# A change to a kernel

A Trainium2 kernel in raw Bass. Each change is traced through the code before it is run; then its result is given, and at the end why.

## The inputs

From the reference program:

~~~python
kernel_name = 'mk_seq_preln_d1_jaxref_r8_c625b3'
~~~

The reference program's inputs, by name, type and shape:

~~~text
L0_attn_x: float32 [4, 1024, 256]
L0_attn_Wqa: float32 [256, 64]
L0_attn_Wqb: float32 [64, 3072]
L0_attn_Wkva: float32 [256, 128]
L0_attn_Wkvb: float32 [64, 4096]
L0_attn_Wout: float32 [2048, 256]
L0_ffn_gate_w: float32 [64, 256]
L0_ffn_mask_up_w: float32 [8, 256, 8]
L0_ffn_gate_proj_w: float32 [8, 176, 256]
L0_ffn_up_proj_w: float32 [8, 176, 256]
L0_ffn_down_proj_w: float32 [8, 256, 176]
L0_ffn_inv_map: int32 [8, 8]
~~~

## The kernel

This version passes the check below. Parts that the changes do not touch are left out, as marked.

~~~python
import numpy as np
import concourse.bass as bass
from concourse import mybir
from contextlib import ExitStack
F32 = mybir.dt.float32
F32R = mybir.dt.float32r
BF16 = mybir.dt.bfloat16
I32 = mybir.dt.int32
ALU = mybir.AluOpType
ACT = mybir.ActivationFunctionType
AX = mybir.AxisListType
B, N, D = 4, 1024, 256
H, NOPE, VD, ROPE = 16, 128, 128, 64
QH = NOPE + ROPE
RANK = 64
P = 128
KC = D // P
# ... lines 18 to 22 left out
G, GS, I, E, TOPK = 8, 8, 176, 64, 8
GI = G * I
MC = GI // P
GU = 2 * I
GB = 2 * P
QC = 512
NC2 = N // QC
PW = [[(4 * c + j + 1) * P for j in range(4)] for c in range(NC2)]
# ... lines 31 to 38 left out
def mm(nc, out, lhsT, rhs, start, stop):
    return nc.tensor.matmul(out, lhsT, rhs, start=start, stop=stop, skip_group_check=True)
# ... lines 41 to 49 left out
def attention_prepare(nc, t, ins):
    with ExitStack() as ctx:
        def sb(name, shape, dt=F32):
            return ctx.enter_context(nc.sbuf_tensor(name, shape, dt))
        def sem(name):
            return ctx.enter_context(nc.semaphore(name))
# ... lines 56 to 125 left out
        HEADS = list(range(4, H)) + [0, 1, 2, 3]
# ... lines 127 to 151 left out
        COUNT = {}
# ... lines 153 to 159 left out
        def before(b, n=1):
# ... lines 161 to 184 left out
        def _(sp):
# ... lines 186 to 192 left out
            def load_in():
                sp.dma_start(raw_in[:], ins["W_in"]).then_inc(in_loaded, 16)
            def load_tables():
                sp.dma_start(t.cosT[:], ins["cos"]).then_inc(tables_loaded, 16)
                sp.dma_start(t.sinT[:], ins["sin"]).then_inc(tables_loaded, 16)
            def load_rope():
                sp.dma_start(raw_pe[:], ins["Wqb_rope"]).then_inc(rope_loaded, 16)
            def load_heads(n):
                sp.dma_start(heads[:, 4 * n:4 * n + 4, :], ins["heads"][:, 4 * n:4 * n + 4, :]).then_inc(heads_loaded[n], 16)
# ... lines 202 to 219 left out
            sp.dma_start(t.ident[:], ins["ident"]).then_inc(ident_loaded, 16)
# ... lines 221 to 285 left out
        def _(act):
# ... lines 287 to 321 left out
            def products_high(x):
                i = x[1]
                h, at = HEADS[i], bank(PR(i))
                r, lat = 64 * (h % 2), slice(P * (h % 2) + 64, P * (h % 2) + 128)
                act.wait_ge(*done(PR(i)))
                nc.scalar.mul(wq_of(h)[:, 0, lat], ps[:, at, 0:RANK], SCALE)
                return nc.scalar.copy(t.w2h[r:r + 64, h // 2, :], ps[r:r + 64, at, RANK:RANK + D])
            def rope_high(x):
                act.wait_ge(rope_loaded, 16)
                for to, pairs in WQ_PARTS:
                    for a in range(2):
                        last = nc.scalar.mul(rope_of(to, a, 0), raw_pe[:, pairs, a], SCALE)
# ... lines 334 to 340 left out
        def _(dve):
# ... lines 342 to 353 left out
            def input_low(x):
                _, b, k, g = x
                to = (slice(None), turn(b) % 2, k, slice(g * QC, (g + 1) * QC))
                dve.wait_ge(*done(XH(b, k, g)))
                return nc.vector.tensor_tensor(xTl[to], ps[:, bank(TX(b, k, g)), :], xTh[to].bitcast(F32), ALU.subtract)
            def query_low(x):
                _, b, c = x
                cols = slice(c * QC, (c + 1) * QC)
# ... lines 362 to 364 left out
            def key_rotated(x):
# ... lines 366 to 371 left out
                return nc.vector.tensor_tensor(rot1[:, c, :], ps[:, bank(PJ(b, c, "k")), :],
                                               t.cosT[:, c * QC:(c + 1) * QC], ALU.mult)
            def key_turned(x):
# ... lines 375 to 379 left out
                return nc.vector.tensor_tensor(rot2[:, c, :], ps[64:128, bank(PJ(b, c, "q")), :],
                                               t.sinT[:, c * QC:(c + 1) * QC], ALU.mult)
            def products_low(x):
                i = x[1]
                h, at = HEADS[i], bank(PR(i))
                r, lat = 64 * (h % 2), slice(P * (h % 2) + 64, P * (h % 2) + 128)
                dve.wait_ge(*done(PH(i)))
                nc.vector.scalar_tensor_tensor(out=wq_of(h)[:, 1, lat], in0=ps[:, at, 0:RANK], scalar=float(SCALE),
                                               in1=wq_of(h)[:, 0, lat].bitcast(F32), op0=ALU.mult, op1=ALU.subtract)
                return nc.vector.tensor_tensor(t.w2l[r:r + 64, h // 2, :], ps[r:r + 64, at, RANK:RANK + D],
                                               t.w2h[r:r + 64, h // 2, :].bitcast(F32), ALU.subtract)
            def rope_low(x):
                dve.wait_ge(*done(RH()))
                for to, pairs in WQ_PARTS:
                    for a in range(2):
                        last = nc.vector.scalar_tensor_tensor(out=rope_of(to, a, 1), in0=raw_pe[:, pairs, a],
                                                              scalar=float(SCALE), in1=rope_of(to, a, 0).bitcast(F32),
                                                              op0=ALU.mult, op1=ALU.subtract)
# ... lines 398 to 404 left out
        def _(pool):
            def scale(x):
                _, b, g = x
                n, at = COUNT[x], (slice(None), b % 2, slice(4 * g, 4 * g + 4))
                pool.wait_ge(*done(ST(b, g)))
                nc.gpsimd.tensor_scalar(vareps[at], aggr[at][:, :, 1], EPS, None, ALU.add).then_inc(epsilon, 1)
                nc.gpsimd.tensor_scalar(nmean[at], aggr[at][:, :, 0], -1.0, None, ALU.mult)
                pool.wait_ge(epsilon, n)
                nc.gpsimd.tensor_tensor(rstd[at], vareps[at], minus_half[:], ALU.pow).then_inc(root, 1)
                pool.wait_ge(root, n)
                return nc.gpsimd.tensor_tensor(shift[at], nmean[at], rstd[at], ALU.mult)
            def key_sum(x):
# ... lines 417 to 419 left out
                return nc.gpsimd.tensor_tensor(rot1[0:64, c, :], rot1[0:64, c, :], rot2[:, c, :], ALU.add)
            def key_low(x):
                _, b, c = x
                cols = slice(c * QC, (c + 1) * QC)
# ... lines 424 to 426 left out
            job = {"scale_ready": scale, "k_added": key_sum, "k_low": key_low}
# ... lines 428 to 430 left out
HT, HN = NT // 2, N // 2
WORDS = [5 * KC * GB, 6 * KC * GB]
PIECES = [[(a, min(a + (1024 if a < 2048 else 512), w)) for a in (0, 1024, 2048, 2560) if a < w] for w in WORDS]
FIRST_QUAD, SECOND_QUAD = (0, 2, 1), (1, 0, 2, 3)
MIXED = {4: [(0, slice(0, 48), P), (1, slice(48, 96), P), (2, slice(96, P), P)],
         5: [(2, slice(0, 16), 160), (3, slice(16, 64), P), (4, slice(64, 112), P), (5, slice(112, P), P)],
         10: [(5, slice(0, 32), 144), (6, slice(32, 80), P), (7, slice(80, P), P)]}
MEMBERS = [MIXED.get(m, [(m if m < 4 else m - 2, slice(0, P), 0)]) for m in range(MC)]
SOFT = [[(0, m)] for m in range(5)] + [[(0, 5), (1, 5)]] + [[(1, m)] for m in range(5)]
# ... lines 440 to 446 stand in the diff
    t.hl_sign, t.eid = sb("hl_sign", [P, 2]), sb("eid", [P, 2])
    t.inv_raw = sb("inv_raw", [P, t.words * E], I32)
    t.inv_f, t.inv_n, t.onehot = sb("inv_f", [P, E]), sb("inv_n", [P, E]), sb("onehot", [P, 2, E])
    t.x2 = [sb("x2_0", [P, HT, D])]
    t.stats, t.aggr, t.rstd = sb("f_stats", [P, HT, 6]), sb("f_aggr", [P, HT, 2]), sb("f_rstd", [P, HT])
    t.vareps, t.minus_half = sb("f_vareps", [P, HT]), sb("minus_half", [P, HT])
    t.r1, t.r8, t.top = sb("r1", [P, HT]), sb("r8", [P, HT * G]), sb("top", [P, HT, 8])
    t.wselT, t.soft_h = sb("wselT", [P, 2, P]), sb("soft_h", [P, HT * G, GS], F32R)
    t.mass, t.massT = sb("mass", [P, 2, G * HT]), sb("mass_turned", [P, G * HT])
# ... lines 456 to 458 left out
    t.xn_first, t.xn_others = t.early_xn.rearrange("p (t d) -> p t d", d=D), t.cosT[:].rearrange("p (t d) -> p t d", d=D)
# ... lines 460 to 466 left out
    t.xn_ready, t.xT_ps, t.xT_h, t.xT_l = sem("f_xn_ready"), sem("f_xT_ps"), sem("f_xT_h"), sem("f_xT_l")
    t.lg_ps, t.lg_sub, t.lg_exp, t.w_sel = sem("logits_ps"), sem("logits_shifted"), sem("logits_exp"), sem("w_selected")
    t.wT_ps, t.wT_sb = sem("wselT_ps"), sem("wselT_sb")
    t.fl_ps, t.fl_sub, t.fl_exp = sem("flat_ps"), sem("flat_shifted"), sem("flat_exp")
    t.soft_rdy, t.sT_ps, t.sT_rdy = sem("soft_ready"), sem("sT_ps"), sem("sT_ready")
# ... lines 472 to 478 stand in the diff
    with ExitStack() as ctx:
        def sb(name, shape, dt=F32):
            return ctx.enter_context(nc.sbuf_tensor(name, shape, dt))
        t.wth, t.wtl = [], []
        t.x2.append(sb("x2_1", [P, HT, D]))
        t.mu4 = sb("mu4", [P, KC, G, 4 * GS])
        for q in range(2):
# ... lines 486 to 492 stand in the diff
    return slice(H % 2 * HN, (H % 2 + 1) * HN)
def load_experts(nc, t, ins, q, pieces):
    for (a, b), raw in list(zip(PIECES[q], t.raw[q]))[pieces]:
        nc.sync.dma_start(raw, ins["gate_up"][:, q * WORDS[0] + a:q * WORDS[0] + b]).then_inc(t.gu_loaded[q], 16)
def columns(w, m, k, u):
    first = ((m % 5 if m < 10 else 5) * KC + k) * GB + u * P
    return w[m // 5 if m < 10 else 1][:, first:first + P]
def both_columns(w, m, k, rows):
# ... lines 501 to 541 stand in the diff
    for a in range(4):
        nc.sync.dma_start(to[a], t.massT[32 * a:32 * a + 32, :]).then_inc(t.mass_kept, 16)
def first_quad_high(nc, t, n):
    (a, b), raw = PIECES[0][n], t.raw[0][n]
    nc.scalar.wait_ge(t.gu_loaded[0], 16 * len(PIECES[0]))
    nc.scalar.copy(t.wth[0][:, a:b], raw).then_inc(t.first_high, 1)
def first_quad_low(nc, t, n):
    (a, b), raw = PIECES[0][n], t.raw[0][n]
    nc.vector.wait_ge(t.first_high, FIRST_QUAD.index(n) + 1)
    nc.vector.tensor_tensor(t.wtl[0][:, a:b], raw, t.wth[0][:, a:b].bitcast(F32), ALU.subtract).then_inc(t.first_low, 1)
def load_router(nc, t, ins):
    nc.sync.dma_start(t.x2[0][:], t.x2_dram.rearrange("b (t p) d -> b p t d", p=P)[0][:, 0:HT, :])\
        .then_inc(t.x2_loaded[0], 16)
    nc.sync.dma_start(t.gw_raw[:], ins["gate_w"]).then_inc(t.r_loaded, 16)
    nc.sync.dma_start(t.hl_sign[:], ins["hl_sign"]).then_inc(t.r_loaded, 16)
    nc.sync.dma_start(t.eid[:], ins["eid"]).then_inc(t.r_loaded, 16)
    nc.sync.dma_start(t.inv_raw[:], ins["inv_map"].partition_broadcast(P)).then_inc(t.r_loaded, 16)
# ... lines 559 to 564 left out
def router_tensor(nc, t, H, part, bank):
    pe = nc.tensor
    if part in (0, 1):
        k, xn = part, t.xn_others if H else t.xn_first
        if k == 0:
            pe.wait_ge(t.xn_ready, HT * (H + 1))
            if H >= 1:
                pe.wait_ge(t.sT_rdy, 2 * H)
        elif H >= 1:
            pe.wait_ge(t.xT_l, 2 * H + 1)
        for i in range(HT):
            last = pe.transpose(bank[:, i * P:(i + 1) * P], xn[:, i, k * P:(k + 1) * P], t.ident[:])
        last.then_inc(t.xT_ps, 1)
    elif part == 2:
        pe.wait_ge(t.xT_l, 2 * H + 2)
        if H == 0:
            pe.wait_ge(t.gw_l, 1)
        for i in range(HT):
            tok = slice(H % 2 * HN + i * P, H % 2 * HN + (i + 1) * P)
            for k in range(KC):
                mm(nc, bank[:, 2 * i * E:2 * (i + 1) * E], t.xTh[:, k, tok],
                   t.gw[:, k].rearrange("p a e -> p (a e)"), k == 0, False)
                last = mm(nc, bank[:, 2 * i * E:(2 * i + 1) * E], t.xTl[:, k, tok], t.gw[:, k, 0], False, k == KC - 1)
        last.then_inc(t.lg_ps, 1)
    elif part == 3:
        pe.wait_ge(t.w_sel, H + 1)
        for i in range(HT // 2):
            last = pe.transpose(bank[:, i * P:(i + 1) * P], t.wsel[:, 2 * i:2 * i + 2, :].rearrange("p t e -> p (t e)"),
                                t.ident[:])
        last.then_inc(t.wT_ps, 1)
    elif part == 4:
        pe.wait_ge(t.wT_sb, H + 1)
        for i in range(HT):
            last = mm(nc, bank[:, i * E:(i + 1) * E], t.wselT[:, i // 2, :], t.onehot[:, i % 2, :], True, True)
        last.then_inc(t.fl_ps, 1)
    else:
        q = part - 5
        if q == 0:
            pe.wait_ge(t.soft_rdy, 4 * H + 4)
        else:
            pe.wait_ge(t.sT_rdy, 2 * H + 1)
        for i in range(HT):
            src = t.sst[:, i * G + 4 * q:i * G + 4 * q + 4, :].rearrange("p g s -> p (g s)")
            last = pe.transpose(bank[:, i * P:(i + 1) * P], src, t.ident[:])
        last.then_inc(t.sT_ps, 1)
def router_scalar(nc, t, H, part, bank):
    act = nc.scalar
    if part in (0, 1):
        act.wait_ge(t.xT_ps, 2 * H + part + 1)
        act.copy(t.xTh[:, part, half_cols(H)], bank).then_inc(t.xT_h, 1)
    elif part == 2:
        act.wait_ge(t.lg_sub, H + 1)
        act.activation(t.sc, t.lg, ACT.Exp).then_inc(t.lg_exp, 1)
    elif part == 3:
        act.wait_ge(t.wT_ps, H + 1)
        act.copy(t.wselT[:].rearrange("p a n -> p (a n)"), bank[:, 0:HT // 2 * P]).then_inc(t.wT_sb, 1)
    elif part == 4:
        act.wait_ge(t.fl_sub, H + 1)
        act.activation(t.sc, t.lg, ACT.Exp).then_inc(t.fl_exp, 1)
    else:
        act.wait_ge(t.sT_ps, 2 * H + part - 4)
        act.copy(t.sT[:, part - 5, half_cols(H)], bank).then_inc(t.sT_rdy, 1)
def router_vector(nc, t, H, part, bank):
# ... lines 628 to 645 left out
    elif part in (1, 2):
# ... lines 647 to 671 left out
    elif part == 6:
# ... lines 673 to 677 left out
        if H > 0:
            dve.wait_ge(t.mass_kept, 64 * H)
        dve.transpose(t.massT[:], t.mass[:, H % 2]).then_inc(t.mass_turned, 1)
# ... lines 681 to 685 left out
    else:
# ... lines 687 to 693 left out
        dve.tensor_copy(t.sst.rearrange("p m (r h s) -> p m r h s", r=2, h=2)[:, :, :, 0, :],
                        t.soft_h[:].bitcast(F32).unsqueeze(2).to_broadcast([P, HT * G, 2, GS])).then_inc(t.soft_rdy, 1)
# ... lines 696 to 710 left out
def router_root(nc, t, H):
    pool = nc.gpsimd
    pool.wait_ge(t.st2, HT * (H + 1))
    pool.tensor_scalar(t.vareps[:], t.aggr[:, :, 1], EPS, None, ALU.add).then_inc(t.ve, 1)
    pool.wait_ge(t.ve, H + 1)
    pool.tensor_tensor(t.rstd[:], t.vareps[:], t.minus_half[:], ALU.pow).then_inc(t.rs, 1)
def router_norm(nc, t, H, i):
    nc.gpsimd.wait_ge(t.rs, H + 1)
    to = t.xn_others if H else t.xn_first
    nc.gpsimd.tensor_scalar(to[:, i, :], t.x2[H % 3][:, i, :], t.aggr[:, i, 0:1], t.rstd[:, i:i + 1], ALU.subtract,
                            ALU.mult).then_inc(t.xn_ready, 1)
def attention(nc, t, ins):
    with ExitStack() as ctx:
        def sb(name, shape, dt=F32):
            return ctx.enter_context(nc.sbuf_tensor(name, shape, dt))
        def sem(name):
            return ctx.enter_context(nc.semaphore(name))
# ... lines 728 to 884 left out
        COUNT, KINDS = {}, {}
# ... lines 886 to 922 left out
        def place(c, j):
# ... lines 924 to 926 left out
        def rotate(eng, x, r):
# ... lines 928 to 930 left out
            eng.wait_ge(q_swapped[k], 32 * ((count(of("raw", x), r) + 1) // 2))
            eng.tensor_tensor(rot2[:, k, :], rot2[:, k, :], t.sinT[:, cols], ALU.mult).then_inc(q_turned, 1)
            eng.tensor_tensor(rot1[0:64, k, :], rot1[0:64, k, :], t.cosT[0:64, cols], ALU.mult).then_inc(q_turned, 1)
            eng.wait_ge(q_turned, 2 * n)
            eng.tensor_tensor(rot1[0:64, k, :], rot1[0:64, k, :], rot2[:, k, :], ALU.add).then_inc(q_add, 1)
        def query_low(eng, x, r):
            _, c, a = x
            cols = slice(c * QC, (c + 1) * QC)
# ... lines 939 to 945 left out
        def _(sp):
# ... lines 947 to 953 left out
            def spread_inverses(x, r):
                c, pair = x[1], r + age(x)
                sp.wait_ge(l_kept[c], KEPT * (pair + 1))
                for a in range(2):
                    row = t.l_dram[c, 4 * a:4 * a + 4].rearrange("m p -> (m p)")
                    sp.dma_start(linv_b[64 * a:64 * a + 64, c, :], row.partition_broadcast(64)).then_inc(l_sb[c], 16)
            def swap(x, r):
                k = rot_slot(x, r)
                sp.wait_ge(q_raw, count(of("raw", x), r))
# ... lines 963 to 970 left out
            def load_keys(b, n, half):
                keys, cols = (t.kTh, t.kTl, t.xq)[n], slice(half * QC, (half + 1) * QC)
# ... lines 973 to 977 left out
            def load_acc(b, n):
                tiles = slice(2 * n, 2 * n + 2)
                sp.dma_start(acc[:, 1 - b % 2, tiles, :], x_v[b][:, tiles, :]).then_inc(acc_loaded[b % 2], 16)
            def store_acc(b, n):
                tiles = slice(2 * n, 2 * n + 2)
# ... lines 983 to 986 left out
            def after_job(r, n):
                b, k = divmod(r, PAIRS)
# ... lines 989 to 1010 left out
                if r == LAST - PAIRS:
                    if n == 1:
                        sp.wait_ge(x2_stored, 64)
                        load_router(nc, t, ins)
                    if n == 4:
                        load_experts(nc, t, ins, 0, slice(0, 1))
                if r == LAST - PAIRS + 1 and n == 3:
                    load_experts(nc, t, ins, 0, slice(1, 2))
            job = {"spw": keep_inverses, "spr": spread_inverses, "sw": swap}
            sp.dma_start(mask[:, N - P:N], ins["mask"]).then_inc(mask_loaded, 16)
            for r in BODIES:
# ... lines 1022 to 1038 left out
                if r == LAST - 1:
                    queries_of_second_half(LAST - 2)
                    load_experts(nc, t, ins, 0, slice(2, 3))
                    sp.wait_ge(pv_done, last_of("p", 0, LAST - 1))
                    sp.dma_start(t.x2[1][:], x2_v[0][:, HT:2 * HT, :]).then_inc(t.x2_loaded[1], 16)
                    sp.dma_start(t.mu4[:], ins["mask_up_w"]).then_inc(t.mu_loaded, 16)
# ... lines 1045 to 1050 stand in the diff
                store_acc(B - 1, n)
        @block.tensor
        def _(pe):
            def run(r):
                def banks_free(x):
                    for y, rr in bank_users(x, r):
                        if y[0] == "s":
                            pe.wait_ge(e_done, count(of("exp", y), rr))
                        elif y[0] == "q":
                            pe.wait_ge(q_raw, count(of("raw", y), rr))
# ... lines 1061 to 1068 left out
                def q_job(x):
# ... lines 1070 to 1076 left out
                    for wp in range(2):
                        last = mm(nc, banks[:, bank_of(x, r), :], t.wqs[:, pair % 2, wp, a * P:(a + 1) * P], rhs, wp == 0, wp == 1)
                    last.then_inc(q_ps, 1)
                def s_job(x):
# ... lines 1081 to 1085 left out
                    w, off = PW[c][j], place(c, j)
                    at = at_of(x, r)
                    tok = slice((4 * c + j) * P, (4 * c + j + 1) * P)
                    ends = sorted({0, min(QC - off, w), w})
                    segs = list(zip(ends, ends[1:]))
                    for k, (q, ks) in enumerate(((qh, (kTh, kTl)), (ql, (kTh,)))):
                        for s, e in segs:
                            for kk, kt in enumerate(ks):
                                last = mm(nc, sps[:, at + s:at + e], q[:, a, tok], kt[:, s:e],
                                          k == 0 and kk == 0, k == 1)
                    last.then_inc(s_ready, 1)
                def pv_job(x):
# ... lines 1098 to 1106 left out
                    for b in range(part * n, (part + 1) * n):
                        for a in range(4):
# ... lines 1109 to 1113 left out
                            for h in range(2):
                                last = mm(nc, banks[64 * h:64 * h + 64, OB + a, s:4 * S32],
# ... lines 1116 to 1118 left out
                def y_job(x):
# ... lines 1120 to 1123 left out
                    for k in range(2):
                        tok = slice((4 * c + 2 * i + k) * P, (4 * c + 2 * i + k + 1) * P)
                        out = banks[:, bank_of(x, r), k * D:(k + 1) * D]
                        for n, (o, w) in enumerate(((oh, t.w2h), (oh, t.w2l), (ol, t.w2h))):
                            last = mm(nc, out, o[:, tok], w[:, pair % PAIRS, :], n == 0, n == 2)
                    last.then_inc(y_ps, 1)
                def router_job(x):
# ... lines 1131 to 1133 left out
                    router_tensor(nc, t, 0, part, router_bank(part))
                def mask_job(x):
                    pe.wait_ge(t.first_low, len(PIECES[0]))
# ... lines 1137 to 1144 left out
        def _(act):
            def run(r):
# ... lines 1147 to 1161 left out
                def exp_job(x):
                    _, c, a, j = x
                    w, at = PW[c][j], at_of(S(c, a, j), r)
# ... lines 1165 to 1200 left out
        def _(dve):
            def run(r):
                def max_job(x):
                    _, c, a, j = x
                    at = at_of(S(c, a, j), r)
# ... lines 1206 to 1209 left out
                    s = sps[:, at:at + PW[c][j]]
                    nc.vector.tensor_tensor_reduce(out=s, in0=s, in1=mask[:, N - PW[c][j]:N], scale=-1.0, scalar=3.0e38,
                                                   op0=ALU.add, op1=ALU.min, accum_out=nmax[:, c, a, j:j + 1])\
# ... lines 1213 to 1232 left out
                def o_job(x):
# ... lines 1234 to 1239 left out
                    nc.vector.tensor_tensor(by_token(o32[:, c, :]),
                                            banks[:, OB:OB + 4, 0:4 * S32].rearrange("p a (j i) -> p a j i", j=4),
                                            by_token(linv_b[:, c, :]), ALU.mult).then_inc(o_sb, 1)
                def acc_job(x):
# ... lines 1244 to 1246 left out
                    to = acc[:, 1 - b % 2, 4 * c + 2 * i:4 * c + 2 * i + 2, :].rearrange("p t d -> p (t d)")
# ... lines 1248 to 1250 left out
                    nc.vector.tensor_tensor(to, banks[:, bank_of(Y(c, i), r), :], to, ALU.add).then_inc(y_added, 1)
# ... lines 1252 to 1256 left out
                def router_job(x):
# ... lines 1258 to 1261 left out
                    router_vector(nc, t, 0, part, {1: router_bank(0), 2: router_bank(1), 3: router_bank(2),
                                                   6: router_bank(4)}.get(part))
                def stats_job(x):
                    router_vector(nc, t, 1, 0, None)
                def mask_job(x):
                    mask_low(nc, t, 0, banks[:, BANK_LAST[MASK], :])
# ... lines 1268 to 1272 left out
                for x in vector_body(r):
                    job[x[0]](x)
                    if r == LAST - 1 and x == INV(0):
                        router_weights_low(nc, t)
                        router_vector(nc, t, 0, 0, None)
# ... lines 1278 to 1282 left out
        def _(pool):
            def run(r):
# ... lines 1285 to 1288 left out
                def olow_job(x):
                    _, c = x
                    cols = slice(c * QC, (c + 1) * QC)
# ... lines 1292 to 1294 left out
                def stats_job(x):
                    router_root(nc, t, 1)
                    for i in range(HT):
                        router_norm(nc, t, 1, i)
                def zero_job(x):
                    pool.wait_ge(t.first_low, len(PIECES[0]))
                    mask_clear(nc, t, 0)
                job = {"rot": rot_job, "low": low_job, "olow": olow_job, "stats": stats_job, "zero": zero_job}
                for x in pool_body(r):
                    job[x[0]](x)
                    if r == LAST - 1 and x == [y for y in pool_body(r) if y[0:2] == ("low", 1)][-1]:
                        pool.wait_ge(q_ps, max(at_pair(Q(1, a), LAST - PAIRS - 1) for a in range(2)))
                        router_root(nc, t, 0)
                        for i in range(HT):
                            router_norm(nc, t, 0, i)
# ... lines 1310 to 1313 left out
def ffn(nc, t, ins, out):
    HALVES = 2 * B
    TOTAL, LAG, SLOTS = HALVES * MC, 2, 3
    with ExitStack() as ctx:
        def sb(name, shape, dt=F32):
# ... lines 1319 to 1325 stand in the diff
        dh, dl = sb("dh", [P, MC, D], F32R), sb("dl", [P, MC, D], F32R)
        aTh, aTl = sb("aTh", [P, SLOTS, HN], F32R), sb("aTl", [P, SLOTS, HN], F32R)
        mass_b = sb("mass_b", [P, MC, HN])
        x2 = t.x2
        banks = ctx.enter_context(nc.psum_tensor("fps", [P, 8, 512], F32))
# ... lines 1331 to 1337 stand in the diff
        mass_loaded = [sem(f"mass_{m}_loaded") for m in range(MC)]
        gate_ps, up_ps, silu_done, weighted, act_done = (sem("gate_ps"), sem("up_ps"), sem("silu_done"), sem("silu_weighted"),
                                                         sem("act_done"))
        aT_h, aT_l, d_done, o_ready = sem("aT_high"), sem("aT_low"), sem("down_done"), sem("out_ready")
        block = ctx.enter_context(nc.Block())
        x2_v = t.x2_dram.rearrange("b (t p) d -> b p t d", p=P)
        out_v = out.rearrange("b (t p) d -> b p t d", p=P)
        def thirds(q):
# ... lines 1346 to 1354 stand in the diff
                first = H % 2 * HT
                return v[H // 2][:, first + tiles.start:first + tiles.stop, :]
            def load(H):
                sp.dma_start(x2[H % 3][:], half(x2_v, H)).then_inc(x_loaded[H % 3], 16)
            def store(H, tiles=slice(0, HT)):
                sp.wait_ge(o_ready, HT * H + tiles.stop)
                sp.dma_start(half(out_v, H, tiles), x2[H % 3][:, tiles, :]).then_inc(x_stored[H % 3], 16)
            def spread_mass(H, m):
                if H > 0:
                    sp.wait_ge(weighted, (H - 1) * MC + m + 1)
                for g, rows, _ in MEMBERS[m]:
                    row = t.mass_dram[H % 2, g]
                    sp.dma_start(mass_b[rows, m, :], row.partition_broadcast(rows.stop - rows.start))\
                        .then_inc(mass_loaded[m], 16)
            sp.wait_ge(t.mass_kept, 64)
            for m in range(4):
# ... lines 1371 to 1377 stand in the diff
                if H > 0:
                    store(H - 1)
                    if H + 2 < HALVES:
                        sp.wait_ge(x_stored[(H - 1) % 3], 16 * ((H - 1) // 3 + 1))
                        load(H + 2)
                keep_mass(nc, t, H + 1)
                sp.wait_ge(t.mass_kept, 64 * (H + 2))
                for m in range(MC):
                    spread_mass(H + 1, m)
            last = HALVES - 1
            store(last - 1)
            for tiles in (slice(0, 2), slice(2, 3), slice(3, 4)):
                store(last, tiles)
            for s in range(3):
                sp.wait_ge(x_stored[s], 16 * (len(range(s, HALVES, 3)) + (2 if last % 3 == s else 0)))
        @block.tensor
        def _(pe):
            def products(n, u):
                H, m = divmod(n, MC)
# ... lines 1397 to 1400 left out
                for k in range(KC):
                    for j, (x, w) in enumerate(((t.xTh, t.wth), (t.xTh, t.wtl), (t.xTl, t.wth))):
                        mm(nc, banks[:, 2 * (n % 2) + u, :], columns(w, m, k, u), x[:, k, tok(H)], k == 0 and j == 0, False)
            def soft(n, u):
                H, m = divmod(n, MC)
# ... lines 1406 to 1413 stand in the diff
                last.then_inc((gate_ps, up_ps)[u], 1)
            def down(n):
                H, m = divmod(n, MC)
                if H == 0 and m % 4 == 0:
# ... lines 1418 to 1420 left out
                pe.wait_ge(aT_l, n + 1)
                for i in range(HT):
                    for j, (a, w) in enumerate(((aTh, dh), (aTh, dl), (aTl, dh))):
                        last = mm(nc, y_of(i), a[:, n % SLOTS, i * P:(i + 1) * P], w[:, m, :], m == 0 and j == 0 and i % 2 == 0,
# ... lines 1425 to 1434 stand in the diff
                if n == 0:
                    for k in (0, 1):
                        products(0, k)
                    products(1, 0)
                    router_tensor(nc, t, 0, 5, r_bank)
                    products(1, 1)
                    for k in (0, 1):
                        for u in range(2):
                            soft(k, u)
                        if k == 0:
                            router_tensor(nc, t, 0, 6, r_bank)
                elif n < TOTAL:
                    for u in range(2):
# ... lines 1448 to 1454 stand in the diff
                if n >= LAG:
                    down(n - LAG)
        @block.scalar
        def _(act):
            def second_quad_high():
                act.wait_ge(t.gu_loaded[1], 16 * len(PIECES[1]))
                for n in SECOND_QUAD:
                    (a, b), raw = PIECES[1][n], t.raw[1][n]
                    nc.scalar.copy(t.wth[1][:, a:b], raw).then_inc(gu_h, 1)
            def down_high(q):
                act.wait_ge(down_loaded, 16)
                m = thirds(q)
                nc.scalar.copy(dh[:, m.start:m.stop, :], raw_d[:, m.start:m.stop, :]).then_inc(d_h, 1)
# ... lines 1468 to 1471 left out
                nc.scalar.activation(sg[:, n % SLOTS, :], banks[:, 2 * (n % 2), :], ACT.Silu).then_inc(silu_done, 1)
            def high(n):
                act.wait_ge(act_done, n + 1)
                if n >= SLOTS:
# ... lines 1476 to 1485 stand in the diff
            for n in range(TOTAL):
# ... lines 1487 to 1498 stand in the diff
        @block.vector
        def _(dve):
            def second_quad_low():
                for n in (0, 2):
                    (a, b), raw = PIECES[1][n], t.raw[1][n]
                    dve.wait_ge(gu_h, SECOND_QUAD.index(n) + 1)
                    nc.vector.tensor_tensor(t.wtl[1][:, a:b], raw, t.wth[1][:, a:b].bitcast(F32), ALU.subtract)\
                        .then_inc(gu_lv, 1)
            def down_low(q):
                dve.wait_ge(d_h, q + 1)
                m = thirds(q)
                nc.vector.tensor_tensor(dl[:, m.start:m.stop, :], raw_d[:, m.start:m.stop, :],
                                        dh[:, m.start:m.stop, :].bitcast(F32), ALU.subtract).then_inc(d_l, 1)
            def gate(n):
                dve.wait_ge(up_ps, n + 1)
                dve.wait_ge(weighted, n + 1)
                if n >= SLOTS:
                    dve.wait_ge(aT_h, n - SLOTS + 1)
                nc.vector.tensor_tensor(act_sb[:, n % SLOTS, :], banks[:, 2 * (n % 2) + 1, :], sg[:, n % SLOTS, :],
                                        ALU.mult).then_inc(act_done, 1)
# ... lines 1519 to 1523 left out
                                        aTh[:, n % SLOTS, :].bitcast(F32), ALU.subtract).then_inc(aT_l, 1)
            def add_up(H):
                dve.wait_ge(d_done, (H + 1) * MC)
                for i in range(HT):
# ... lines 1528 to 1537 stand in the diff
                gate(n)
                if n == 0:
# ... lines 1540 to 1549 stand in the diff
                    add_up(n // MC - 1)
            low(TOTAL - 1)
            add_up(HALVES - 1)
        @block.gpsimd
        def _(pool):
            def second_quad_low():
                for n in (1, 3):
                    (a, b), raw = PIECES[1][n], t.raw[1][n]
                    pool.wait_ge(gu_h, SECOND_QUAD.index(n) + 1)
                    nc.gpsimd.tensor_tensor(t.wtl[1][:, a:b], raw, t.wth[1][:, a:b].bitcast(F32), ALU.subtract)\
                        .then_inc(gu_lp, 1)
            def weigh(n):
                H, m = divmod(n, MC)
                pool.wait_ge(silu_done, n + 1)
# ... lines 1564 to 1569 stand in the diff
            pool.wait_ge(gu_lp, 2)
            mask_clear(nc, t, 1)
# ... lines 1572 to 1583 stand in the diff
    with ExitStack() as ctx:
        t = Shared()
        t.wq_dram = nc.dram_tensor("wq_scratch", [PAIRS, P, 2, WQ], F32, kind="Internal").ap()
        t.kq_dram = nc.dram_tensor("keys_scratch", [2, P, 3, N], F32, kind="Internal").ap()
        t.v_dram = nc.dram_tensor("values_scratch", [B, N, RANK], F32, kind="Internal").ap()
        t.l_dram = nc.dram_tensor("inverses_scratch", [2, 8, P], F32, kind="Internal").ap()
        t.mass_dram = nc.dram_tensor("mass_scratch", [2, G, HN], F32, kind="Internal").ap()
        t.x2_dram = nc.dram_tensor("x2_scratch", [B, N, D], F32, kind="Internal").ap()
        t.ident = ctx.enter_context(nc.sbuf_tensor("ident", [P, P], F32))
        def shared(name, shape, dt=F32):
            return ctx.enter_context(nc.sbuf_tensor(name, shape, dt))
        def sem(name):
            return ctx.enter_context(nc.semaphore(name))
        with nc.sbuf_tensor("raw_numbers", [P, 10 * N], F32) as raw:
            t.early_x = [raw[:, 2 * N * k:2 * N * (k + 1)] for k in range(2)]
            t.early_xn = raw[:, 8 * N:9 * N]
            t.raw = [[raw[:, (4 + q) * N:(5 + q) * N], raw[:, (6 + q) * N:(7 + q) * N],
                      raw[:, (8 + q) * N + HN:(9 + q) * N]] for q in range(2)]
            t.raw[0].pop()
# ... lines 1603 to 1606 left out
        router_state(t, ins, shared, sem)
        t.values_stored = sem("values_stored")
        with ExitStack() as at:
            def sb(name, shape, dt=F32):
# ... lines 1611 to 1616 stand in the diff
            early_experts(nc, t)
            attention_prepare(nc, t, ins)
            attention(nc, t, ins)
        ffn(nc, t, ins, out)
def constants():
# ... lines 1622 to 1626 left out
    return {
# ... lines 1628 to 1631 left out
        "hl_sign": np.stack([np.where(p % 32 < 16, 1, -1), (p % 32 >= 16)], 1).astype(np.float32),
        "eid": np.stack([np.where(p // 64 == h, p % 64, -1) for h in range(2)], 1).astype(np.float32),
    }
def kernel(L0_attn_x, L0_attn_Wqa, L0_attn_Wqb, L0_attn_Wkva, L0_attn_Wkvb, L0_attn_Wout, L0_ffn_gate_w,
# ... lines 1636 to 1642 left out
    arrays = {k: np.asarray(v) for k, v in arrays.items()}
    wqa, wkva = arrays.pop("Wqa"), arrays.pop("Wkva")
    even, odd, latent = wkva[:, RANK::2], wkva[:, RANK + 1::2], wkva[:, 0:RANK]
    arrays["W_in"] = np.stack([np.concatenate([wqa, odd, even], 1), np.concatenate([even, odd, latent], 1)])\
        .reshape(2, KC, P, P).transpose(2, 0, 1, 3)
# ... lines 1648 to 1653 left out
    arrays = {k: np.asarray(v) for k, v in arrays.items()}
    gate, up = arrays.pop("gate_proj_w"), arrays.pop("up_proj_w")
    arrays["gate_up"] = np.stack([v.reshape(GI, D)[DIMS].reshape(MC, P, KC, P) for v in (gate, up)], 1)\
        .transpose(4, 0, 3, 1, 2).reshape(P, sum(WORDS))
    arrays["down"] = arrays.pop("down_proj_w").transpose(0, 2, 1).reshape(GI, D)[DIMS]
    arrays["gate_w"] = arrays["gate_w"].T.reshape(KC, P, E).transpose(1, 0, 2)
    arrays["mask_up_w"] = np.tile(arrays["mask_up_w"].transpose(1, 0, 2).reshape(KC, P, G, GS).transpose(1, 0, 2, 3),
                                  (1, 1, 1, 4))
    arrays = {k: np.ascontiguousarray(v) for k, v in arrays.items()}
    arrays["inv_map"] = np.ascontiguousarray(L0_ffn_inv_map).reshape(-1).view(np.int32)
    arrays.update(constants())
    ins, feed = {}, {}
    for k, v in arrays.items():
        ins[k] = nc.dram_tensor(f"in_{k}", v.shape, mybir.dt.from_np(v.dtype), kind="ExternalInput").ap()
        feed[f"in_{k}"] = v
    out = nc.dram_tensor("out", (B, N, D), F32, kind="ExternalOutput").ap()
    build(nc, ins, out)
    r = run_bass_kernel_spmd(nc, [feed], core_ids=[0])
    return r.results[0]["out"]
~~~

## The check

Each version is built for the chip and then run in the instruction-level simulator with its race detector on. The run must end, and the outputs must be finite and agree with the reference within bounds. A version can fail by a data race, a semaphore race, a deadlock, NaN or inf, wrong values, a read of memory that it has not written, or a refusal by the build. The simulator fills memory that was never written with NaN and refuses most reads of bytes that still belong to an earlier tile.

## Change 1, to the kernel above

~~~diff
--- before.py
+++ after.py
@@ -440,7 +440,7 @@
 DIMS = [g * I + first + r for members in MEMBERS for g, rows, first in members for r in range(rows.stop - rows.start)]
 MASK_WORDS = 448
 EARLY_AT = 2 * 2 * WQ + N + 2 * PAIRS * D
-EARLY_WORDS = 2 * sum(WORDS) + 2 * HT * D + KC * G * 4 * GS + 2 * MASK_WORDS
+EARLY_WORDS = 2 * sum(WORDS) + 2 * HT * D + KC * G * 4 * GS + 4 * MASK_WORDS
 def router_state(t, ins, sb, sem):
     t.words = ins["inv_map"].shape[0] // E
     t.gw_raw, t.gw = sb("gw_raw", [P, KC, E]), sb("gw_high_low", [P, KC, 2, E], F32R)
@@ -472,7 +472,8 @@
     t.first_high, t.first_low = sem("first_quad_high"), sem("first_quad_low")
     t.mu_loaded, t.x2_stored = sem("mask_up_loaded"), sem("x2_stored")
     t.mw_ps, t.mw_h, t.mw_rdy = sem("mw_ps"), sem("mw_high"), sem("mw_ready")
-    t.mw_zero, t.mass_turned, t.mass_kept = sem("mw_zero"), sem("mass_turned"), sem("mass_kept")
+    t.mw_zero, t.mw_l, t.mass_turned, t.mass_kept = sem("mw_zero"), sem("mw_low"), sem("mass_turned"), sem("mass_kept")
+    t.down_loaded = sem("down_loaded")
     t.mwz = [[t.kTh[:, q, GB * n:GB * n + GB] for n in range(4)] + [t.kTl[:, q, GB * n:GB * n + GB] for n in range(2)]
              for q in range(2)]
 def early_experts(nc, t):
@@ -486,7 +487,7 @@
             t.wth.append(sb(f"wth_{q}", [P, WORDS[q]], F32R))
             t.wtl.append(sb(f"wtl_{q}", [P, WORDS[q]], F32R))
         t.x2.append(sb("x2_2", [P, HT, D]))
-        t.mwh = sb("mwh", [P, 2, MASK_WORDS], F32R)
+        t.mwh, t.mw = sb("mwh", [P, 2, MASK_WORDS], F32R), sb("mw", [P, 2, MASK_WORDS], F32R)
     t.raw[0].append(t.raw_third)
     t.raw[1].append(t.v32[:, 1].rearrange("p t c -> p (t c)"))
 def half_cols(H):
@@ -501,41 +502,54 @@
     q = 0 if m < 5 else 1
     first = ((m - 5 * q) * KC + k) * GB
     return w[q][:, first:first + GB].rearrange("p (u c) -> p u c", u=2)[:, :, rows]
-def mask_places(q):
-    blocks = [(m, 0, P) for m in range(6 * q, 6 * q + 4)] + [(10 if q else 4, 2 * P, 48)] + ([(5, 352, 48)] if q else [])
-    return [(g, m, rows, first, width) for m, first, width in blocks for g, rows, _ in MEMBERS[m]]
-def mask_part(v, g, rows, first, width):
-    row = slice(32 * (g % 4), 32 * (g % 4) + 32)
-    return v[row, first:first + 2 * width].rearrange("p (u c) -> p u c", u=2)[:, :, 0:rows.stop - rows.start]
+def mask_windows(q):
+    pure = [(4 * q + gg, 6 * q + gg, 0, P, 0) for gg in range(4)]
+    mixed = {}
+    for m, at in [(10, GB)] + [(5, GB + 96)] if q else [(4, GB)]:
+        for gg in range(4):
+            mixed[m, gg] = (4 * q + gg, m, 0, 48, at)
+        for g, rows, _ in MEMBERS[m]:
+            mixed[m, g % 4] = (g, m, min(rows.start, P - 48), 48, at)
+    return pure + list(mixed.values())
+def mask_words(q):
+    return slice(0, GB + 96 * (q + 1))
 def mask_products(nc, t, q, bank):
     nc.tensor.wait_ge(t.mu_loaded, 16)
     for n, (k, part) in enumerate([(k, part) for k in range(KC) for part in (t.wth, t.wtl)]):
-        for g, m, rows, first, width in mask_places(q):
-            last = mm(nc, mask_part(bank, g, rows, first, width), t.mu4[:, k, g, :],
-                      both_columns(part, m, k, rows).bitcast(F32), n == 0 and width == P, n == 3)
+        for g, m, first, width, at in mask_windows(q):
+            to = bank[32 * (g % 4):32 * (g % 4) + 32, at:at + 2 * width].rearrange("p (u c) -> p u c", u=2)
+            last = mm(nc, to, t.mu4[:, k, g, :], both_columns(part, m, k, slice(first, first + width)).bitcast(F32),
+                      n == 0 and at == 0, n == 3)
     last.then_inc(t.mw_ps, 1)
+def mask_high(nc, t, q, bank):
+    nc.scalar.wait_ge(t.mw_ps, q + 1)
+    nc.scalar.activation(t.mwh[:, q, mask_words(q)], bank[:, mask_words(q)], ACT.Copy, scale=t.hl_sign[:, 0:1])        .then_inc(t.mw_h, 1)
+def mask_low(nc, t, q, bank):
+    nc.vector.wait_ge(t.mw_h, q + 1)
+    nc.vector.scalar_tensor_tensor(out=t.mw[:, q, mask_words(q)], in0=bank[:, mask_words(q)], scalar=t.hl_sign[:, 1:2],
+                                   in1=t.mwh[:, q, mask_words(q)].bitcast(F32), op0=ALU.mult, op1=ALU.add)        .then_inc(t.mw_l, 1)
 def mask_clear(nc, t, q):
     nc.gpsimd.memset(t.kTh[:, q, :].bitcast(F32), 0.0).then_inc(t.mw_zero, 1)
     nc.gpsimd.memset(t.kTl[:, q, 0:2 * GB].bitcast(F32), 0.0).then_inc(t.mw_zero, 1)
-def mask_high(nc, t, q, bank):
-    nc.scalar.wait_ge(t.mw_ps, q + 1)
-    for g, m, rows, first, width in mask_places(q):
-        row = slice(32 * (g % 4), 32 * (g % 4) + 32)
-        last = nc.scalar.activation(mask_part(t.mwh[:, q, :], g, rows, first, width),
-                                    mask_part(bank, g, rows, first, width), ACT.Copy, scale=t.hl_sign[row, 0:1])
-    last.then_inc(t.mw_h, 1)
-def mask_low(nc, t, q, bank):
-    nc.vector.wait_ge(t.mw_h, q + 1)
-    nc.vector.wait_ge(t.mw_zero, 2 * q + 2)
-    for g, m, rows, first, width in mask_places(q):
-        row = slice(32 * (g % 4), 32 * (g % 4) + 32)
-        entry = g % 4 if width == P else 5 if m == 5 else 4
-        to = t.mwz[g // 4][entry][row, :].rearrange("p (u c) -> p u c", u=2)[:, :, rows]
-        last = nc.vector.scalar_tensor_tensor(out=to, in0=mask_part(bank, g, rows, first, width),
-                                              scalar=t.hl_sign[row, 1:2],
-                                              in1=mask_part(t.mwh[:, q, :], g, rows, first, width).bitcast(F32),
-                                              op0=ALU.mult, op1=ALU.add)
-    last.then_inc(t.mw_rdy, 1)
+def mask_spread(nc, t, q):
+    nc.gpsimd.wait_ge(t.mw_l, q + 1)
+    nc.gpsimd.wait_ge(t.mw_zero, 2 * q + 2)
+    copied = MASK_DONE[4] if q else 0
+    for m in (5, 6, 7, 8, 9, 10) if q else range(5):
+        for g, rows, _ in MEMBERS[m]:
+            row = slice(32 * (g % 4), 32 * (g % 4) + 32)
+            if m in MIXED:
+                at = GB + 96 if m == 5 else GB
+                first = rows.start - min(rows.start, P - 48)
+                entry = t.mwz[g // 4][5 if m == 5 else 4]
+                src = t.mw[row, q, at:at + 96].rearrange("p (u c) -> p u c", u=2)[:, :, first:first + rows.stop - rows.start]
+                to = entry[row, :].rearrange("p (u c) -> p u c", u=2)[:, :, rows]
+            else:
+                src, to = t.mw[row, q, 0:GB], t.mwz[q][g % 4][row, :]
+            nc.gpsimd.tensor_copy(to, src).then_inc(t.mw_rdy, 1)
+            copied += 1
+            nc.gpsimd.wait_ge(t.mw_rdy, copied)
+MASK_DONE = [sum(len(MEMBERS[k]) for k in range(m + 1)) for m in range(MC)]
 def keep_mass(nc, t, H):
     nc.sync.wait_ge(t.mass_turned, H + 1)
     to = t.mass_dram[H % 2].rearrange("g (t a i) -> a (g t) i", a=4, i=32)
@@ -1045,6 +1059,8 @@
             scores_of(LAST - 1)
             queries_of_second_half(LAST - 1)
             load_experts(nc, t, ins, 1, slice(0, 4))
+            sp.wait_ge(t.first_low, len(PIECES[0]))
+            sp.dma_start(t.raw_d, ins["down"].rearrange("(m p) d -> p m d", p=P)).then_inc(t.down_loaded, 16)
             keep_mass(nc, t, 0)
             all_added(LAST - 1)
             for n in range(4):
@@ -1319,7 +1335,8 @@
             return ctx.enter_context(nc.sbuf_tensor(name, shape, dt))
         def sem(name):
             return ctx.enter_context(nc.semaphore(name))
-        raw_d = sb("raw_down", [P, MC, D])
+        raw_d, down_loaded = t.raw_d, t.down_loaded
+        sb("down_here", [P, MC * D])
         sg, act_sb = sb("sg", [P, SLOTS, HN]), sb("act_sb", [P, SLOTS, HN])
         sb("filler", [P, EARLY_AT - 2 * SLOTS * HN - MC * D])
         sb("early", [P, EARLY_WORDS])
@@ -1331,7 +1348,6 @@
         r_bank = banks[:, 7, :]
         def y_of(i):
             return banks[:, 4 + i // 2, i % 2 * D:(i % 2 + 1) * D]
-        down_loaded = sem("down_loaded")
         gu_h, gu_lv, gu_lp = sem("gate_up_high"), sem("gate_up_low_by_vector"), sem("gate_up_low_by_pool")
         d_h, d_l = sem("down_high"), sem("down_low")
         x_loaded, x_stored = t.x2_loaded, [sem(f"f_x_stored_{k}") for k in range(3)]
@@ -1346,9 +1362,16 @@
             return range(4 * q, min(4 * q + 4, MC))
         def tok(H):
             return slice(H % 2 * HN, (H % 2 + 1) * HN)
-        PE_AT = {0: 2, 1: 3, 2: 4, 3: 6, 4: 7, 5: 9, 6: 10}
-        ACT_AT = {0: 2, 1: 3, 2: 5, 3: 6, 4: 8, 5: 9, 6: 10}
-        DVE_AT = {0: 0, 1: 2, 2: 3, 3: 4, 4: 5, 5: 5, 6: 7, 7: 8}
+        PE_AT = {0: 0, 1: 1, 2: 2, 3: 4, 4: 5, 5: 8, 6: 9}
+        ACT_AT = {0: 0, 1: 1, 2: 3, 3: 4, 4: 6, 5: 8, 6: 9}
+        DVE_AT = {1: 0, 2: 1, 3: 2, 4: 3, 5: 3, 6: 5, 7: 6}
+        def router_parts(at, n):
+            H, m = divmod(n, MC)
+            def place_of(place):
+                if H > 0:
+                    return place
+                return place + 1 if place >= 8 else place + 2
+            return [(H + 1, part) for part, place in at.items() if place_of(place) == m and H + 1 < HALVES]
         @block.sync
         def _(sp):
             def half(v, H, tiles=slice(0, HT)):
@@ -1371,7 +1394,6 @@
                 spread_mass(0, m)
             load(2)
             sp.wait_ge(t.x2_stored, 64 * B)
-            sp.dma_start(raw_d[:], ins["down"].rearrange("(m p) d -> p m d", p=P)).then_inc(down_loaded, 16)
             for m in range(4, MC):
                 spread_mass(0, m)
             for H in range(HALVES - 1):
@@ -1406,8 +1428,8 @@
                 entries = SOFT[m]
                 if u == 0 and m in (0, 5):
                     pe.wait_ge(t.sT_rdy, 2 * H + (1 if m == 0 else 2))
-                if u == 0 and H == 0 and m in (0, 5):
-                    pe.wait_ge(t.mw_rdy, 1 if m == 0 else 2)
+                if u == 0 and H == 0:
+                    pe.wait_ge(t.mw_rdy, MASK_DONE[m])
                 for q, e in entries:
                     last = mm(nc, banks[:, 2 * (n % 2) + u, :], t.mwz[q][e][:, u * P:(u + 1) * P], t.sT[:, q, tok(H)],
                               False, (q, e) == entries[-1])
@@ -1425,10 +1447,8 @@
                                   m == MC - 1 and j == 2)
                 last.then_inc(d_done, 1)
             def parts(n):
-                H, m = divmod(n, MC)
-                for part, at in PE_AT.items():
-                    if at == m and H + 1 < HALVES:
-                        router_tensor(nc, t, H + 1, part, r_bank)
+                for H, part in router_parts(PE_AT, n):
+                    router_tensor(nc, t, H, part, r_bank)
             for n in range(TOTAL + LAG):
                 if n == 1:
                     continue
@@ -1448,7 +1468,7 @@
                         products(n, u)
                         soft(n, u)
                     parts(n)
-                    if n == 3:
+                    if n == 2:
                         pe.wait_ge(gu_lv, 2)
                         pe.wait_ge(gu_lp, 2)
                         mask_products(nc, t, 1, banks[:, 6, :])
@@ -1476,10 +1496,8 @@
                     act.wait_ge(d_done, n - SLOTS + 1)
                 nc.scalar.copy(aTh[:, n % SLOTS, :], act_sb[:, n % SLOTS, :]).then_inc(aT_h, 1)
             def parts(n):
-                H, m = divmod(n, MC)
-                for part, at in ACT_AT.items():
-                    if at == m and H + 1 < HALVES:
-                        router_scalar(nc, t, H + 1, part, r_bank)
+                for H, part in router_parts(ACT_AT, n):
+                    router_scalar(nc, t, H, part, r_bank)
             second_quad_high()
             router_scalar(nc, t, 0, 5, r_bank)
             router_scalar(nc, t, 0, 6, r_bank)
@@ -1487,12 +1505,11 @@
                 silu(n)
                 if n == 0:
                     down_high(0)
-                if n == 1:
-                    down_high(1)
-                    down_high(2)
                 if n > 0:
                     high(n - 1)
-                if n == 3:
+                if n in (1, 2):
+                    down_high(n)
+                if n == 2:
                     mask_high(nc, t, 1, banks[:, 6, :])
                 parts(n)
             high(TOTAL - 1)
@@ -1528,10 +1545,11 @@
                     tile = x2[H % 3][:, i, :]
                     nc.vector.tensor_tensor(tile, y_of(i), tile, ALU.add).then_inc(o_ready, 1)
             def parts(n):
+                for H, part in router_parts(DVE_AT, n):
+                    router_vector(nc, t, H, part, r_bank)
                 H, m = divmod(n, MC)
-                for part, at in DVE_AT.items():
-                    if at == m and H + 1 < HALVES and (H > 0 or part > 0):
-                        router_vector(nc, t, H + 1, part, r_bank)
+                if m == 8 and H + 2 < HALVES:
+                    router_vector(nc, t, H + 2, 0, r_bank)
             router_vector(nc, t, 0, 7, None)
             second_quad_low()
             for n in range(TOTAL):
@@ -1540,10 +1558,9 @@
                     down_low(0)
                 if n > 0:
                     low(n - 1)
-                if n == 1:
-                    down_low(1)
-                    down_low(2)
-                if n == 4:
+                if n in (2, 3):
+                    down_low(n - 1)
+                if n == 2:
                     mask_low(nc, t, 1, banks[:, 6, :])
                 parts(n)
                 if n % MC == LAG - 1 and n > MC:
@@ -1564,6 +1581,7 @@
                 pool.wait_ge(mass_loaded[m], 16 * len(MEMBERS[m]) * (H + 1))
                 nc.gpsimd.tensor_tensor(sg[:, n % SLOTS, :], sg[:, n % SLOTS, :], mass_b[:, m, :], ALU.mult)\
                     .then_inc(weighted, 1)
+            mask_spread(nc, t, 0)
             pool.wait_ge(t.soft_rdy, 2)
             second_quad_low()
             pool.wait_ge(gu_lv, 2)
@@ -1572,12 +1590,15 @@
             for n in range(TOTAL):
                 H, m = divmod(n, MC)
                 weigh(n)
-                if m in (0, 1) and 0 < H < HALVES - 1:
-                    if m == 0:
-                        router_root(nc, t, H + 1)
-                        pool.wait_ge(t.xT_ps, 2 * H + 2)
-                    for i in range(2 * m, 2 * m + 2):
-                        router_norm(nc, t, H + 1, i)
+                if n == 3:
+                    pool.wait_ge(weighted, 4)
+                    mask_spread(nc, t, 1)
+                if m in (9, 10) and H + 2 < HALVES:
+                    if m == 9:
+                        router_root(nc, t, H + 2)
+                        pool.wait_ge(t.xT_ps, 2 * H + 4)
+                    for i in range(2 * (m - 9), 2 * (m - 9) + 2):
+                        router_norm(nc, t, H + 2, i)
 class Shared:
     pass
 def build(nc, ins, out):
@@ -1611,6 +1632,8 @@
                 return at.enter_context(nc.sbuf_tensor(name, shape, dt))
             with nc.sbuf_tensor("raw_third", [P, 2 * WQ], F32) as raw:
                 t.raw_third = raw[:]
+            with nc.sbuf_tensor("raw_down", [P, MC, D], F32) as raw:
+                t.raw_d = raw[:]
             t.wqs = sb("wqs", [P, 2, 2, WQ], F32R)
             t.sinT = sb("sinT", [64, N])
             t.w2h, t.w2l = sb("w2h", [P, PAIRS, D], F32R), sb("w2l", [P, PAIRS, D], F32R)
~~~

### Trace

1. The hunks in order.
- `EARLY_WORDS` grows by `2 * MASK_WORDS` = 896 words.
- New semaphores `t.mw_l` and `t.down_loaded`.
- New tensor `t.mw` [P, 2, 448] F32R in `early_experts`.
- `mask_windows` replaces `mask_places`; `mask_high` and `mask_low` become one instruction each over `mask_words(q)`; new `mask_spread` on GpSimd copies `t.mw` into `t.mwz`, counted by `mw_rdy` against `MASK_DONE`.
- Attention's sync queue loads `down` into `t.raw_d` after `first_low`.
- `ffn` takes `raw_d = t.raw_d` and allocates a placeholder `down_here`; its own semaphore and DMA go.
- `PE_AT`, `ACT_AT`, `DVE_AT` shift; `router_parts` offsets them for H = 0.
- `soft` waits `mw_rdy >= MASK_DONE[m]`.
- `mask_products(1)`, `mask_high(1)`, `mask_low(1)` move to n = 2; `down_high` and `down_low` are spread out.
- Vector statistics for H + 2 at m = 8; Pool root and norm at m = 9, 10; `mask_spread` at the start and at n = 3.
- `build` allocates `raw_down` in a `with` that closes at once.

2. Windows. q = 0: pure windows g = 0..3, columns 0:256, `at == 0` so start on n = 0, one quadrant each. For m = 4 the members give firsts 0, 48, min(96, 80) = 80, and g = 3 keeps the default; all at 256:352, the last 96 columns of `mask_words(0)`. q = 1: m = 10 at 256:352 with g = 4 (default), 5, 6 (first 32), 7 (first 80); m = 5 at 352:448 with g = 2 (quadrant 2, first 0), 3 (16), 4 (64), 5 (80). Every quadrant and column read by `mask_high` is written. The Trainium skill, PSUM — Partial Sum Buffer, states that the start flag clears the bits of the bank on the written quadrants, so the mixed windows overwrite at n = 0 and add afterwards.

3. Spread indices. m = 4, g = 2: first = 96 − 80 = 16, source 16:48, 32 wide, target 96:128. m = 5, g = 5: 112 − 80 = 32, source 32:48, target 112:128. The mixed widths agree and stay within 48. Member counts 1,1,1,1,3,4,1,1,1,1,3 give `MASK_DONE` = 1,2,3,4,7,11,12,13,14,15,18; spread 0 ends at 7, spread 1 starts from `MASK_DONE[4]` = 7 and ends at 18. The counts match. Operands are SBUF only, as GpSimd needs.

4. Do the cleared and copied bytes of `kTh`/`kTl` stay ordered? m = 5 writes `mwz[0][5]` and `mwz[1][5]` after `mw_zero >= 4`, which covers both clears; both are issued on Pool before n = 3. `soft` reads entry (0, 5) only behind `mw_rdy >= 11`.

5. Is there a cycle at n = 2, 3? `mask_spread(1)` needs `mw_l >= 2` ← Vector n = 2 ← `mw_h >= 2` ← Scalar n = 2 ← PE n = 2, after `gu_lv`, `gu_lp`. PE then runs `down(0)`, needing `aT_l >= 1` (Vector n = 1) and `down_low(0)`. Scalar at n = 2 does `silu(2)`, `high(1)` (`act_done >= 2`, Vector n = 1), `down_high(2)`, then `mask_high`. Vector's `gate(3)` needs `weighted >= 4`, raised before spread 1; `weigh(4)` follows a spread whose inputs all belong to n = 2. No cycle appears. Bank 6 is not among `y_of` (banks 4, 5).

6. Router places for H = 0: PE 2,3,4,6,7,9,10; Scalar 2,3,5,6,8,9,10; Vector 2,3,4,5,5,7,8: the old values. For H > 0 all move two earlier. PE part 0 at m = 0 waits `xn_ready >= HT * (H + 2)`, raised by Pool at m = 10 of the previous half, which needs only `weigh` and `rs`. Pool's `xT_ps >= 2 * H + 4` is the count after both transposes of router H + 1, so `xn_others` is free. Vector statistics for H + 2 at m = 8 read `x2[(H + 2) % 3]`, loaded after `store(H - 1)`, whose `add_up` ran at m = 1. `sT_rdy >= 2 * H` before part 0 is raised at m = 9 or 10 of the previous half. The waits inside `router_vector` are left out.

7. Where does `t.raw_d` lie? `raw_third` and `raw_down` each open and close before `t.wqs = sb("wqs", ...)`, so with stack allocation all start at one base. `raw_down` is MC·D = 11 × 256 = 2816 words per partition; `raw_third` is 2·WQ words and `wqs` 4·WQ, its slot `pair % 2` being 2·WQ. WQ's line is left out; `raw_third` is the raw source of piece (2048, 2560) of `PIECES[0]`, 512 words, so 2·WQ = 512 if the copy shapes agree. Then `wqs` slot 0 is words 0:512, slot 1 is 512:1024, `sinT` 1024:2048, and `w2h` starts at 2048 = 2·2·WQ + N, the first terms of `EARLY_AT`. `w2h` spans PAIRS·D words (2048 with eight pairs).

8. So the DMA into `raw_d` writes words 0:2816: both `wqs` slots, `sinT`, and the first 768 words of `w2h`, pairs 0, 1, 2 of `w[:, pair % PAIRS, :]`. In `ffn`, `down_here` holds the same 2816 words at the base, and the filler formula keeps `early` at `EARLY_AT`, so the data survives into `ffn`.

9. What orders that DMA against the attention readers? The new wait is `first_low >= 3`, which covers the reads of `raw_third` by `first_quad_high` and `first_quad_low`. Before it stand `scores_of(LAST - 1)` and `queries_of_second_half(LAST - 1)`, whose bodies are left out; `all_added(LAST - 1)` comes after the DMA. `q_job` reads `t.wqs[:, pair % 2]`, `rotate` reads `t.sinT` on Vector or Pool, and `y_job` reads `t.w2h[:, pair % PAIRS, :]`.

10. The last `y_job`s read the last pair or two (indices 6, 7), words 3584 upward, outside the range. Reads of pairs 0..2 lie five or more bodies back. The same queue already loads `raw_third` over `wqs` slot 0 after `queries_of_second_half(LAST - 2)`, so the matching call for LAST − 1 plausibly frees slot 1, and a wait on the last scores would come after the rotations reading `sinT`. The early `y_job`s precede the `pv_done` waited at `r == LAST - 1` in PE program order; the Trainium skill, TensorE: Matmul & The Clock Gate, states that matmuls complete in program order. That closes `w2h`; `sinT` and slot 1 rest on lines not printed.

11. Name ownership. `down_high` and `down_low` read `raw_d`, written under that name by the DMA, behind `down_loaded >= 16` and `d_h`. Nothing writes `down_here`. Later reads of `w2h` pairs 0..2, `sinT` or `wqs` under their own names would be refused; none appears in the printed lines. `mw` is written by `mask_low` before `mask_spread` reads behind `mw_l`.

12. Space grows by 3584 bytes per partition in `ffn`; the total cannot be formed. `d_h` and `d_l` keep their order 1, 2, 3, with `down_low(1)` at Vector n = 2 ahead of `down(4)` at PE n = 6.

13. Weighing. No printed line shows a certain fault: counts, indices and the wait graph agree. The riskiest new access is the `raw_d` DMA over `wqs`, `sinT` and part of `w2h`, closed by `first_low` and by the `scores_of` and `queries_of_second_half` calls before it, if their waits reach the last rotations. A data race there is the leading alternative, then a reordering fault in the router or lack of space. A pass is forecast with moderate confidence.

Verdict before the run: it passes the check (chance of passing: 57 in 100).

### Result

The version passed the check. It also gave the right result on a Trainium2 chip.

## Why change 1 passed

A near version failed with a data race:

~~~text
RaceCondition: Serialization hazard (Pool instruction with Q7 core 0 reading SBUF partitions 32-47 then Pool instruction with Q7 core 2 reading SBUF partitions 32-47): the earlier instruction is Pool instruction #644 and engine Pool is only synchronized with Pool instructions through #638 when the current instruction issues; two Q7 cores both reading, or both writing, the same 16 SBUF partitions at the same time can corrupt data and hang the Pool engine (seen on trn2 hardware). Make the Pool engine wait for the earlier instruction's completion before it issues the current one.
Earlier instruction:
[cut]
~~~

From that version to this one:

~~~diff
--- before.py
+++ after.py
@@ -535,4 +535,5 @@
     nc.gpsimd.wait_ge(t.mw_l, q + 1)
     nc.gpsimd.wait_ge(t.mw_zero, 2 * q + 2)
+    copied = MASK_DONE[4] if q else 0
     for m in (5, 6, 7, 8, 9, 10) if q else range(5):
         for g, rows, _ in MEMBERS[m]:
@@ -547,4 +548,6 @@
                 src, to = t.mw[row, q, 0:GB], t.mwz[q][g % 4][row, :]
             nc.gpsimd.tensor_copy(to, src).then_inc(t.mw_rdy, 1)
+            copied += 1
+            nc.gpsimd.wait_ge(t.mw_rdy, copied)
 MASK_DONE = [sum(len(MEMBERS[k]) for k in range(m + 1)) for m in range(MC)]
 def keep_mass(nc, t, H):
@@ -1365,6 +1368,9 @@
         def router_parts(at, n):
             H, m = divmod(n, MC)
-            later = 2 if H == 0 else 0
-            return [(H + 1, part) for part, place in at.items() if place + later == m and H + 1 < HALVES]
+            def place_of(place):
+                if H > 0:
+                    return place
+                return place + 1 if place >= 8 else place + 2
+            return [(H + 1, part) for part, place in at.items() if place_of(place) == m and H + 1 < HALVES]
         @block.sync
         def _(sp):
@@ -1586,4 +1592,5 @@
                 weigh(n)
                 if n == 3:
+                    pool.wait_ge(weighted, 4)
                     mask_spread(nc, t, 1)
                 if m in (9, 10) and H + 2 < HALVES:
~~~

The weakest place is the new run of GpSimd copies in `mask_spread`. The near version issued them with no wait between them, and its message reports two Pool instructions, #644 and a later one, in which Q7 core 0 and Q7 core 2 both read SBUF partitions 32-47 while Pool was synchronized only through #638.

The rule comes from the message: two Q7 cores reading, or writing, the same 16 partitions at once can corrupt data and hang Pool. The Trainium skill, GPSIMD Engine Reference, warns that consecutive Pool instructions are no barrier between cores, but it names only stale reads after a write. On trn2 this has been seen to corrupt data and hang the engine, as the message says; no chip run of the near version is shown.

The printed message is cut before it names the pair, but its core numbers narrow it. If cores count from an instruction's first partition, core 0 reading 32-47 makes the earlier one start at partition 32, which fits a copy with `row` = 32:64. Core 2 reading 32-47 then makes the later one start at partition 0 and span at least 48 partitions, so it is a wider Pool instruction such as those of `second_quad_low` or `weigh`, not another 32-partition copy.

This version adds `copied += 1` and `nc.gpsimd.wait_ge(t.mw_rdy, copied)`, so each copy completes before the next Pool instruction issues; `copied` runs 1..7 for q = 0 and, from `MASK_DONE[4]` = 7, 8..18 for q = 1. `pool.wait_ge(weighted, 4)` finishes `weigh(3)` before the second spread. The reported order has the copy first, so the `mw_rdy` wait is the one that covers it; the `weighted` wait covers the opposite order, `weigh(3)` before a copy. Neither wait was run alone. The third difference, `place_of`, mends a separate fault: with `place + later` the near version sent place 9 to 11, past the last m of 10, so part 6 of router 1 was never issued on PE or Scalar. The earlier kernel had no such copies: VectorE wrote `t.mwz` in `mask_low`.

The trace in hindsight. The pass was reached past the real risk: step 13 named the `raw_d` DMA as riskiest, while the near run points to Pool ordering in `mask_spread`. Step 3 recounted `MASK_DONE` correctly (7, 18) but checked only widths, counts and SBUF legality; step 5 read `weighted` only for cycles. Neither asked what the per-copy `mw_rdy` wait and `pool.wait_ge(weighted, 4)` protect. Step 6 is false in one clause: for H > 0 not all parts move two earlier, since parts 5 and 6 on PE and Scalar move only one (9 and 10 to 8 and 9); the verdict does not rest on it. Steps 7, 9 and 10 rested on left-out lines (WQ, PAIRS, `scores_of`, `queries_of_second_half`), step 6 on the waits in `router_vector`. The check settles the doubts on the `raw_d` overlap, router order and space; the chip run gave the right result.

To carry over. When a change adds GpSimd instructions on a partition sub-range next to other Pool instructions, check that Pool waits for each one's completion semaphore before and after, even where both only read.
